# A change to a kernel

A Trainium2 kernel in raw Bass. Each change is traced through the code before it is run; then its result is given, and at the end why.

## The inputs

From the reference program:

~~~python
kernel_name = 'mk_perceiver_d2_seqx_r8_040a48'
~~~

The reference program's inputs, by name, type and shape:

~~~text
x: float32 [16, 64, 128]
ctx_1024: float32 [16, 1601, 128]
L0_xattn_wq: float32 [128, 128]
L0_xattn_bq: float32 [128]
L0_xattn_wk: float32 [128, 128]
L0_xattn_bk: float32 [128]
L0_xattn_wv: float32 [128, 128]
L0_xattn_bv: float32 [128]
L0_xattn_wo: float32 [128, 128]
L0_xattn_bo: float32 [128]
L0_attn_W_KQV: float32 [384, 128]
L0_attn_W_O: float32 [128, 128]
L0_ffn_router_w: float32 [8, 128]
L0_ffn_w1: float32 [128, 1024]
L0_ffn_w2: float32 [1024, 128]
L1_xattn_ln1_w: float32 [128]
L1_xattn_ln1_b: float32 [128]
L1_xattn_ln2_w: float32 [128]
L1_xattn_ln2_b: float32 [128]
L1_xattn_Wq: float32 [128, 1024]
L1_xattn_Wkv: float32 [128, 2048]
L1_xattn_Wo: float32 [1024, 128]
L1_attn_time_decay: float32 [16, 1]
L1_attn_time_first: float32 [16, 1]
L1_attn_time_mix: float32 [1, 1, 128]
L1_attn_Wk: float32 [128, 128]
L1_attn_Wv: float32 [128, 128]
L1_attn_Wr: float32 [128, 128]
L1_attn_Wo: float32 [128, 128]
L1_ffn_w1: float32 [128, 512]
L1_ffn_b1: float32 [512]
L1_ffn_w2: float32 [512, 128]
L1_ffn_b2: float32 [128]
~~~

## The kernel

This version passes the check below. Parts that the changes do not touch are left out, as marked.

~~~python
import math
from contextlib import ExitStack
import concourse.bass as bass
from concourse import mybir
ALU = mybir.AluOpType
ACT = mybir.ActivationFunctionType
AX_X = mybir.AxisListType.X
F32 = mybir.dt.float32
F32R = mybir.dt.float32r
U32 = mybir.dt.uint32
P = 128
D = 128
BATCH, SEQ, CTX = 16, 64, 1601
TOKENS = BATCH * SEQ
TOK_TILES = TOKENS // P
# ... lines 16 to 19 left out
FULL = CTX // P
TAIL = CTX - FULL * P
BANK = 512
# ... lines 23 to 35 left out
def quad_chunk(c, width):
    return slice(c * BANK, min((c + 1) * BANK, width))
# ... lines 38 to 71 left out
def attend(nc, g, lay, ctx):
# ... lines 73 to 76 left out
    keys, tiles = lay.keys, lay.tiles
    groups = [tiles[4 * c:4 * c + 4] for c in range(CHUNKS)]
    prob = [sb(f"prob{i}", [P, keys + 1]) for i in range(2)]
    p_hi = [sb(f"p_hi{i}", [P, len(tiles), DUO * P], F32R) for i in range(2)]
    p_lo = [sb(f"p_lo{i}", [P, len(tiles), DUO * P], F32R) for i in range(2)]
    maxima_of = (slice(0, 2 * BANK), slice(2 * BANK, 3 * BANK), slice(3 * BANK, keys))
    exps_of = (slice(0, 2 * BANK), slice(2 * BANK, keys))
# ... lines 84 to 90 left out
    score_ps = ctx.enter_context(nc.psum_tensor(tag + "score_ps", [P, CHUNKS * BANK], F32))
    turn_ps = [ctx.enter_context(nc.psum_tensor(f"{tag}turn_ps{i}", [P, BANK], F32)) for i in range(2)]
    pv_ps = ctx.enter_context(nc.psum_tensor(tag + "pv_ps", [P, BANK], F32))
    scratch = ctx.enter_context(nc.psum_tensor(tag + "scratch", [P, BANK], F32))
# ... lines 95 to 150 left out
    def _(pe):
# ... lines 152 to 159 left out
        def turn(k, kind, s, c):
# ... lines 161 to 164 left out
            for i, (rows, col) in enumerate(groups[c]):
                rows = rows if c < 3 else TAIL
                last = nc.tensor.transpose(turn_ps[c % 2][0:rows, P * i:P * i + P], prob[(s - 1) % 2][:, col:col + rows], ident)
# ... lines 168 to 179 left out
        def body(k, kind):
            for s in range(SLOTS):
# ... lines 182 to 187 left out
                for c in range(CHUNKS):
                    if before and c % 2 == 0:
                        pe.wait_ge(exp_done, (pair - 1) * 2 + c // 2 + 1)
                    cols = slice(c * BANK, min(c * BANK + BANK, keys + keys % 2))
# ... lines 192 to 228 left out
    def _(act):
# ... lines 230 to 241 left out
        def high_halves(k, kind, s, c):
# ... lines 243 to 249 left out
            else:
                last = nc.scalar.activation(p_hi[u][0:TAIL, 12:14, P * j:P * j + P], turn_ps[1][0:TAIL, 0:2 * P].rearrange("p (t q) -> p t q", t=2), ACT.Copy)
# ... lines 252 to 284 left out
    def _(dve):
# ... lines 286 to 288 left out
        def low_halves(k, s, c):
# ... lines 290 to 295 left out
            else:
                part = (slice(0, TAIL), slice(12, 14), slice(P * j, P * j + P))
                last = nc.vector.tensor_tensor(p_lo[u][part], turn_ps[1][0:TAIL, 0:2 * P].rearrange("p (t q) -> p t q", t=2),
# ... lines 299 to 356 left out
TILES_A = FULL + 1
# ... lines 358 to 383 left out
    octet, at = divmod(STEPS * n + s + 3, STEPS)
# ... lines 385 to 400 left out
def cross_attention_0(nc, g, dram):
# ... lines 402 to 404 left out
    tiles = [(P if t < FULL else TAIL, P * t) for t in range(TILES_A)]
    step_tiles = [tiles[2 * s:2 * s + 2] for s in range(STEPS)]
    widths = [min(BANK, CTX - BANK * c) for c in range(CHUNKS)]
    number, side_number = number_jobs_0(), number_sides()
    with ExitStack() as ctx:
# ... lines 410 to 412 left out
        xn = g.fold_raw[:, 0:TOK_TILES, :]
# ... lines 414 to 430 left out
        prob = [sb(f"prob{i}", [P, 2, BANK]) for i in range(3)]
# ... lines 432 to 434 left out
        st_ps = [ctx.enter_context(nc.psum_tensor(f"a_st_ps{i}", [P, 2, BANK], F32)) for i in range(2)]
        side_ps = [ctx.enter_context(nc.psum_tensor(f"a_side_ps{i}", [P, BANK], F32)) for i in range(2)]
        pv_ps = ctx.enter_context(nc.psum_tensor("a_pv_ps", [P, BANK], F32))
        scratch = ctx.enter_context(nc.psum_tensor("a_scratch", [P, BANK], F32))
        loaded, ctx_loaded, weights_loaded, rest_loaded, zeroed = (sem(n) for n in ("loaded", "ctx_loaded", "weights_loaded", "rest_loaded", "zeroed"))
        pads_set, ones_set, pv_cleared = (sem(n) for n in ("pads_set", "ones_set", "pv_cleared"))
# ... lines 441 to 485 left out
        def _(sp):
            def load_ctx(b):
                sp.dma_start(ctx_in[:, 0:FULL, :],
                             dram.ctx[b:b + 1, 0:FULL * P, :].rearrange("o (p t) d -> p (o t) d", t=FULL)).then_inc(ctx_loaded, 16)
                sp.dma_start(ctx_in[0:TAIL, FULL, :],
# ... lines 491 to 498 left out
            def stack_first_keys():
                sp.wait_ge(k_high, CHUNKS)
                sp.wait_ge(pads_set, 1)
# ... lines 502 to 581 left out
        def _(pe):
            def scores(n, s):
# ... lines 584 to 591 left out
                for i, (rows, col) in enumerate(step_tiles[s]):
                    for v in range(2):
                        last = nc.tensor.matmul(st_ps[t % 2][0:rows, i, 256 * v:256 * v + 256], stack[:, m, 2 * u + v, col:col + rows],
                                                q_bd[m][:, 2 * u + v].rearrange("p h q -> p (h q)"), start=True, stop=True)
                last.then_inc(scored, 1)
            def side_product(side):
# ... lines 598 to 607 left out
                if what == "max":
# ... lines 609 to 612 left out
                    if i < 3 * QUAD:
                        c = i % 3
                        last = of_pair(bank[:], i // 3, slice(c * BANK, c * BANK + BANK))
                    else:
                        for j in range(QUAD):
                            last = of_pair(bank[:, 66 * j:66 * j + 66], j, slice(3 * BANK, CTX + 1))
# ... lines 619 to 638 left out
            def scratch_job(job):
# ... lines 640 to 646 left out
                if what == "ctx_t":
# ... lines 648 to 650 left out
                    for i, (rows, _) in enumerate(tiles[4 * c:4 * c + 4]):
# ... lines 652 to 655 left out
                elif what == "q":
                    last = nc.tensor.matmul(scratch[0:ONES_AT], wq3[:, job[1]].rearrange("p i r -> p (i r)"), xn_t[:, BANK:2 * BANK], start=True, stop=True)
                else:
                    for i, (rows, col) in enumerate(tiles[4 * job[1]:4 * job[1] + 4]):
                        last = nc.tensor.matmul(scratch[0:rows, P * i:P * i + D], ctx_t[:, col:col + rows], wv[:], start=True, stop=True)
                last.then_inc(job_ready, 1)
            def turn_context(b, c, bank):
                for i, (rows, _) in enumerate(tiles[4 * c:4 * c + 4]):
# ... lines 664 to 668 left out
            def make_values(c):
                for i, (rows, col) in enumerate(tiles[4 * c:4 * c + 4]):
                    last = nc.tensor.matmul(value_bank(c)[0:rows, P * i:P * i + D], ctx_t[:, col:col + rows], wv[:], start=True, stop=True)
                last.then_inc(first_values, 1)
            def turn_tokens(i):
                pe.wait_ge(xn_done, i + 1)
                nc.tensor.transpose(context_bank(i // 4)[:, P * (i % 4):P * (i % 4) + P], xn[:, i, :], ident).then_inc(xn_turned, 1)
# ... lines 676 to 690 left out
            for v in range(GROUPS):
                if v >= 2:
                    pe.wait_ge(first_low[0], v - 1)
                nc.tensor.matmul(q_bank(v)[0:ONES_AT], wq3[:, v].rearrange("p i r -> p (i r)"), xn_t[:, 0:BANK], start=True, stop=True).then_inc(q_proj, 1)
# ... lines 695 to 703 left out
            pe.wait_ge(pads_set, 1)
# ... lines 705 to 740 left out
        def _(act):
# ... lines 742 to 752 left out
            def take(job):
# ... lines 754 to 767 left out
                else:
                    n, rows = (4, P) if c < 3 else (1, TAIL)
# ... lines 770 to 797 left out
            for c in range(CHUNKS):
                n, rows = (4, P) if c < 3 else (1, TAIL)
# ... lines 800 to 816 left out
        def _(dve):
            def take_side(side):
# ... lines 819 to 823 left out
                if what == "max":
# ... lines 825 to 829 left out
                    else:
                        out = chunk_max[:, :, 3]
                        rows = bank[:, 0:66 * QUAD].rearrange("p (j k) -> p j k", j=QUAD)[:, :, 0:TAIL]
# ... lines 833 to 856 left out
            def high_queries(i):
                v, cols = i % GROUPS, slice(i // GROUPS * BANK, i // GROUPS * BANK + BANK)
                nc.vector.tensor_copy(q_st[:, v, cols].bitcast(F32R), q_raw[i % 2][:]).then_inc(q_high, 1)
            def low_queries(i):
                v, cols = i % GROUPS, slice(i // GROUPS * BANK, i // GROUPS * BANK + BANK)
# ... lines 862 to 869 left out
            def normed_tokens(i):
                nc.vector.tensor_scalar(xn[:, i, :], g.x_tok[:, i, :], mean_var[:, i, 0:1], rstd[:, i:i + 1],
                                        ALU.subtract, ALU.mult).then_inc(xn_done, 1)
            def take_turned(c):
                dve.wait_ge(xn_turned, 4 * c + 4)
                nc.vector.tensor_copy(xn_t[:, c * BANK:c * BANK + BANK], context_bank(c)).then_inc(xn_t_done, 1)
# ... lines 876 to 879 left out
            nc.vector.memset(stack[0:ONES_AT, :, :, CTX:CTX + 1].bitcast(U32), 0).then_inc(pads_set, 1)
# ... lines 881 to 992 left out
def rest_of_layer_0(nc, g, dram):
# ... lines 994 to 996 left out
    with ExitStack() as ctx:
        def sb(name, shape, dt=F32):
            return ctx.enter_context(nc.sbuf_tensor("b_" + name, shape, dt))
        def two(name, shape, dt=F32):
# ... lines 1001 to 1018 left out
        best, place, place_f = sb("best", [P, 8]), sb("place", [P, 8], U32), sb("place_f", [P, 2])
# ... lines 1020 to 1030 left out
        s_ps = ctx.enter_context(nc.psum_tensor("b_s_ps", [P, 2, BANK], F32))
        h_ps = ctx.enter_context(nc.psum_tensor("b_h_ps", [P, 2, BANK], F32))
        qk_ps = ctx.enter_context(nc.psum_tensor("b_qk_ps", [P, BANK], F32))
        in_ps = ctx.enter_context(nc.psum_tensor("b_in_ps", [P, BANK], F32))
        out_ps = ctx.enter_context(nc.psum_tensor("b_out_ps", [P, BANK], F32))
        turn_ps = ctx.enter_context(nc.psum_tensor("b_turn_ps", [P, BANK], F32))
# ... lines 1037 to 1381 left out
        def _(dve):
            tt, ts, stt, reduce = nc.vector.tensor_tensor, nc.vector.tensor_scalar, nc.vector.scalar_tensor_tensor, nc.vector.tensor_reduce
            cos, sin = (g.consts[:, col:col + SEQ].unsqueeze(1).broadcast_to([P, 4, SEQ]) for col in (C_COS, C_SIN))
# ... lines 1385 to 1534 left out
def rest_of_layer_1(nc, g, dram, out):
# ... lines 1536 to 1542 left out
    with ExitStack() as ctx:
# ... lines 1544 to 1550 left out
        to_left, to_right, seen = sb("to_left", [P, 1]), sb("to_right", [P, 1]), sb("seen", [P, 1])
# ... lines 1552 to 1563 left out
        turn_ps, kr_ps, v_ps, proj_ps, turn2_ps, out_ps = (bank(n, [P, BANK], 1)[0] for n in (
# ... lines 1565 to 1849 left out
def cross_attention_1(nc, g, dram):
    LAT = FULL + 1
    KEYS = CTX + SEQ
    lay = Named()
    lay.tag, lay.keys, lay.norm_cols, lay.last_output = "c_", KEYS, BANK, True
    lay.tiles = [(P if t < FULL else TAIL, P * t) for t in range(FULL + 1)] + [(SEQ, CTX)]
    xt = [("x_t", c) for c in range(CHUNKS)]
    half = [None] * 3 + [("norm",)] + [None] * 5 + [xt[0], xt[1], ("norm",), xt[2], None, xt[3], None]
    lay.jobs = [half[:7] + [("out",)] + half[8:], half]
    with ExitStack() as ctx:
        t = Named()
        def allocate(own):
# ... lines 1862 to 1868 left out
            t.xn = sb("xn", [P, LAT + 1, D])
            t.v_hi = [sb(f"v_hi{m}", [P, LAT + 1, D], F32R) for m in range(2)]
            t.v_lo = [sb(f"v_lo{m}", [P, LAT + 1, D], F32R) for m in range(2)]
            t.x_hi = [sb(f"x_hi{m}", [P, KEYS + 1], F32R) for m in range(2)]
            t.x_lo = [sb(f"x_lo{m}", [P, KEYS + 1], F32R) for m in range(2)]
            t.q_raw = sb("q_raw", [P, HEADS * SEQ])
            t.q_hi = [sb(f"q_hi{m}", [P, HEADS * SEQ], F32R) for m in range(2)]
            t.q_lo = [sb(f"q_lo{m}", [P, HEADS * SEQ], F32R) for m in range(2)]
            t.u_t = sb("u_t", [P, HEADS, 2, SEQ])
            t.ones, t.ones_r = sb("ones", [P, P]), sb("ones_r", [P, P], F32R)
            t.rden_hi, t.rden_lo = sb("rden_hi", [P, QUAD], F32R), sb("rden_lo", [P, QUAD])
            t.diag_hi, t.diag_lo = sb("diag_hi", [P, QUAD, P], F32R), sb("diag_lo", [P, QUAD, P], F32R)
            t.rden_split = sem("rden_split")
            t.waits, t.pool_waits, t.loaded, t.ctx_loaded, t.q_loaded, t.set_up, t.stat = (sem(n) for n in ("waits", "pool_waits", "loaded", "ctx_loaded", "q_loaded", "set_up", "stat"))
            t.aggr, t.eps, t.rstd_done, t.shift_done, t.centred = (sem(n) for n in ("aggr", "eps", "rstd_done", "shift_done", "centred"))
            t.weighted, t.xn_done, t.q_split, t.pads_set, t.weights_loaded = (sem(n) for n in ("weighted", "xn_done", "q_split", "pads_set", "weights_loaded"))
            t.v_high, t.v_split = sem("v_high"), sem("v_split")
        lay.allocate = allocate
        def load_ctx(sp, b):
            sp.dma_start(t.ctx[:, 0:FULL, :],
                         dram.ctx[bass.ds(b, 1), 0:FULL * P, :].rearrange("o (p t) d -> p (o t) d", t=FULL)).then_inc(t.ctx_loaded, 16)
            sp.dma_start(t.ctx[0:TAIL, FULL, :],
                         dram.ctx[bass.ds(b, 1), FULL * P:CTX, :].rearrange("o p d -> p (o d)")).then_inc(t.ctx_loaded, 16)
        def load_q(sp, b):
            sp.dma_start(t.q_raw[:], dram.q1[bass.ds(b, 1)].rearrange("o p n -> p (o n)")).then_inc(t.q_loaded, 16)
        def sync_start(sp):
            load_ctx(sp, 0)
            load_q(sp, 0)
            sp.dma_start(t.weight[:], dram.L1_xattn_ln1_w.partition_broadcast(P)).then_inc(t.loaded, 16)
            sp.dma_start(t.bias[:], dram.L1_xattn_ln1_b.partition_broadcast(P)).then_inc(t.loaded, 16)
            sp.wait_ge(t.q_split, 2)
            load_q(sp, 1)
            sp.wait_ge(t.xn_done, CHUNKS)
            load_ctx(sp, 1)
            load_rest_1(sp, g, dram, t.weights_loaded)
        def sync_body(sp, k, kind):
            if kind != "last":
                for m in range(2):
                    b = 2 * k + m + 2
                    sp.wait_ge(t.q_split, 2 * b)
                    load_q(sp, b)
                    sp.wait_ge(t.xn_done, CHUNKS * b)
                    load_ctx(sp, b)
        lay.sync_start, lay.sync_body, lay.sync_end = sync_start, sync_body, lambda sp: sp.wait_ge(t.weights_loaded, LOADS_1)
        def split_queries(pool, b, m):
            wait_apart(pool, t.q_loaded, (b + 1) * 16, t.pool_waits)
            nc.gpsimd.tensor_copy(t.q_hi[m][:], t.q_raw[:]).then_inc(t.q_split, 1)
            pool.wait_ge(t.q_split, 2 * b + 1)
            nc.gpsimd.tensor_tensor(t.q_lo[m][:], t.q_raw[:], t.q_hi[m][:].bitcast(F32), ALU.subtract).then_inc(t.q_split, 1)
        def factors(pool, b):
            pool.wait_ge(t.eps, 2 * (b + 1))
            nc.gpsimd.tensor_tensor(t.rstd[:], t.rstd[:], t.half[:], ALU.pow).then_inc(t.rstd_done, 1)
            pool.wait_ge(t.rstd_done, b + 1)
            nc.gpsimd.tensor_tensor(t.shift[:], t.shift[:], t.rstd[:], ALU.mult).then_inc(t.shift_done, 1)
        def normed_rows(eng, ops, b, m, first, waits):
            wait_apart(eng, t.shift_done, b + 1, waits)
            for i in range(FULL + 1):
                rows = lay.tiles[i][0]
                ops.tensor_scalar(t.ctx[0:rows, i, :], t.ctx[0:rows, i, :], t.rstd[0:rows, i:i + 1], t.shift[0:rows, i:i + 1],
                                  ALU.mult, ALU.add).then_inc(t.centred, 1)
            for c in range(CHUNKS):
                n = 4 if c < 3 else 1
                rows, tiles = (P if c < 3 else TAIL), slice(4 * c, 4 * c + n)
                eng.wait_ge(t.centred, (FULL + 1) * b + 4 * c + n)
                w, bias = (v[0:rows].unsqueeze(1).broadcast_to([rows, n, D]) for v in (t.weight, t.bias))
                ops.tensor_tensor(t.ctx[0:rows, tiles, :], t.ctx[0:rows, tiles, :], w, ALU.mult).then_inc(t.weighted, 1)
                eng.wait_ge(t.weighted, CHUNKS * b + c + 1)
                if c == 0 and not (isinstance(b, int) and b == 0):
                    eng.wait_ge(lay.own.half_taken, CHUNKS * b)
                if c == 3:
                    ops.tensor_copy(t.xn[0:SEQ, LAT, :], g.lat_rows[:, bass.ds(b, 1), :].rearrange("p o d -> p (o d)"))
                ops.tensor_tensor(t.xn[0:rows, tiles, :], t.ctx[0:rows, tiles, :], bias, ALU.add).then_inc(t.xn_done, 1)
        def split_rows(eng, ops, b, m, first, waits):
            if not first:
                wait_apart(eng, lay.own.pv_done, CHUNKS * QUADS * (b - 1), waits)
            wait_apart(eng, t.xn_done, CHUNKS * (b + 1), waits)
            for c in range(CHUNKS):
                for rows, tiles in (((P, slice(4 * c, 4 * c + 4)),) if c < 3 else ((TAIL, slice(FULL, FULL + 1)), (SEQ, slice(LAT, LAT + 1)))):
                    last = ops.tensor_copy(t.v_hi[m][0:rows, tiles, :], t.xn[0:rows, tiles, :])
                last.then_inc(t.v_high, 1)
            for c in range(CHUNKS):
                eng.wait_ge(t.v_high, CHUNKS * b + c + 1)
                for rows, tiles in (((P, slice(4 * c, 4 * c + 4)),) if c < 3 else ((TAIL, slice(FULL, FULL + 1)), (SEQ, slice(LAT, LAT + 1)))):
                    last = ops.tensor_tensor(t.v_lo[m][0:rows, tiles, :], t.xn[0:rows, tiles, :], t.v_hi[m][0:rows, tiles, :].bitcast(F32), ALU.subtract)
                last.then_inc(t.v_split, 1)
        def pool_start(pool):
            nc.gpsimd.memset(t.half[:], -0.5).then_inc(t.set_up, 1)
            nc.gpsimd.memset(t.ones[:], 1.0).then_inc(t.set_up, 1)
            pool.wait_ge(t.set_up, 2)
            nc.gpsimd.tensor_copy(t.ones_r[:], t.ones[:]).then_inc(t.set_up, 1)
            factors(pool, 0)
            split_queries(pool, 0, 0)
            split_rows(pool, nc.gpsimd, 0, 0, True, t.pool_waits)
        def pool_prepare(pool, k, kind, m):
            b = 2 * k + m + 1
            first = kind == "first" and m == 0
            if not first:
                pool.wait_ge(lay.own.scores_ready, (b - 1) * PAIRS * CHUNKS)
            split_queries(pool, b, (m + 1) % 2)
            factors(pool, b)
            normed_rows(pool, nc.gpsimd, b, (m + 1) % 2, first, t.pool_waits)
        def pool_split(pool, k, kind, m):
            split_rows(pool, nc.gpsimd, 2 * k + m + 1, (m + 1) % 2, kind == "first" and m == 0, t.pool_waits)
# ... lines 1972 to 1978 stand in the diff
                c = what[1]
# ... lines 1980 to 1986 stand in the diff
            pe.wait_ge(own.pv_taken, 4 * k)
            for h in range(HEADS):
                last = nc.tensor.matmul(own.scratch[:, 0:D], t.u_t[:, h], g.wvo[:, h, :], start=(h == 0), stop=(h == HEADS - 1))
            return last
        def pe_operands_ready(pe, k, kind, m, u):
            if u == 0:
                pe.wait_ge(t.q_split, 2 * (2 * k + m) + 2)
                pe.wait_ge(lay.own.scratch_free, CHUNKS if kind == "first" and m == 0 else
                           lay.own.number_after(k, kind, PAIRS * m - 2, "b"))
        def pe_values_ready(pe, b):
            pe.wait_ge(t.v_split, CHUNKS * (b + 1))
# ... lines 1998 to 2004 stand in the diff
                last = nc.tensor.matmul(out, v_hi, lay.own.p_lo[u][0:rows, i, :], start=False, stop=(i == LAT))
            return last
        lay.pe_start, lay.pe_job = pe_start, pe_job
        def split_diag(pool, q, rden, ident, diag_done):
            wait_apart(pool, lay.own.rden_done, q + 1, t.pool_waits)
            nc.gpsimd.tensor_copy(t.rden_hi[:], rden[:]).then_inc(t.rden_split, 1)
            pool.wait_ge(t.rden_split, 2 * q + 1)
            nc.gpsimd.tensor_tensor(t.rden_lo[:], rden[:], t.rden_hi[:].bitcast(F32), ALU.subtract).then_inc(t.rden_split, 1)
            pool.wait_ge(t.rden_split, 2 * q + 2)
            for out, part in ((t.diag_hi, t.rden_hi[:].bitcast(F32)), (t.diag_lo, t.rden_lo[:])):
                last = nc.gpsimd.tensor_tensor(out[:], ident.unsqueeze(1).broadcast_to([P, QUAD, P]),
                                               part.unsqueeze(2).broadcast_to([P, QUAD, P]), ALU.mult)
            last.then_inc(diag_done, 1)
        def pe_norm(pe, diag):
            nc.tensor.matmul(lay.own.scratch[:], t.ones_r[:], t.diag_hi[:].rearrange("p j q -> p (j q)"), start=True, stop=False)
            return nc.tensor.matmul(lay.own.scratch[:], t.ones_r[:], t.diag_lo[:].rearrange("p j q -> p (j q)"), start=False, stop=True)
        lay.pe_norm, lay.split_diag = pe_norm, split_diag
        lay.pe_operands_ready, lay.pe_values = pe_operands_ready, pe_values
        def score_passes(m, u, j):
            cols = slice(P * (QUAD * u + j), P * (QUAD * u + j) + P)
            return [(t.q_hi[m][:, cols], t.x_hi[m]), (t.q_hi[m][:, cols], t.x_lo[m]), (t.q_lo[m][:, cols], t.x_hi[m])]
        lay.score_passes = score_passes
        def act_take(act, what, m):
            if what[0] == "x_t":
                cols = quad_chunk(what[1], KEYS)
                nc.scalar.activation(t.x_hi[m][:, cols], lay.own.scratch[:, 0:cols.stop - cols.start], ACT.Copy).then_inc(lay.own.half_taken, 1)
        lay.act_start, lay.act_take = (lambda act: None), act_take
        def x_low(dve, c, b, m):
            cols = quad_chunk(c, KEYS)
            dve.wait_ge(lay.own.half_taken, CHUNKS * b + c + 1)
            nc.vector.tensor_tensor(t.x_lo[m][:, cols], lay.own.scratch[:, 0:cols.stop - cols.start], t.x_hi[m][:, cols].bitcast(F32),
                                    ALU.subtract).then_inc(lay.own.scratch_free, 1)
        def add_output(dve, tile):
            row = g.x_tok[:, bass.ds(tile, 1), :].rearrange("p o d -> p (o d)")
            nc.vector.tensor_tensor(row, lay.own.scratch[:, 0:D], row, ALU.add).then_inc(lay.own.scratch_free, 1)
        def dve_take(dve, entry, base, k, kind, s):
            what, n = entry
            if what[0] == "x_t":
                x_low(dve, what[1], 2 * k + s // PAIRS + 1, (s // PAIRS + 1) % 2)
            elif what[0] == "out":
                dve.wait_ge(lay.own.scratch_ready, base + n + 1)
                add_output(dve, k - 1)
        def statistics(dve, b, i):
            if i == 0:
                dve.wait_ge(t.ctx_loaded, (b + 1) * 32)
            rows = lay.tiles[i][0]
            nc.vector.bn_stats(t.stats[0:rows, i, :], t.ctx[0:rows, i, :]).then_inc(t.stat, 1)
        def means(dve, b, tiles):
            wait_apart(dve, t.stat, (FULL + 1) * b + tiles[-1] + 1, t.waits)
            for i in tiles:
                rows = lay.tiles[i][0]
                nc.vector.bn_aggr(t.mean_var[0:rows, i, :], t.stats[0:rows, i, :]).then_inc(t.aggr, 1)
            if tiles[-1] == FULL:
                dve.wait_ge(t.aggr, (FULL + 1) * (b + 1))
                if not (isinstance(b, int) and b == 0):
                    dve.wait_ge(t.xn_done, CHUNKS * b)
                nc.vector.tensor_scalar(t.rstd[:], t.mean_var[:, :, 1], LN_EPS, None, ALU.add).then_inc(t.eps, 1)
                nc.vector.tensor_scalar(t.shift[:], t.mean_var[:, :, 0], -1.0, None, ALU.mult).then_inc(t.eps, 1)
        def dve_start(dve):
# ... lines 2064 to 2070 stand in the diff
            dve.wait_ge(t.loaded, 32)
            normed_rows(dve, nc.vector, 0, 0, True, t.waits)
            for c in range(CHUNKS):
                x_low(dve, c, 0, 0)
        def dve_between(dve, k, kind, s, c):
            m, n = divmod(s, PAIRS)
            if n < 3 and not (kind == "last" and m == 1):
                statistics(dve, 2 * k + m + 1, 4 * n + c)
        def dve_extra(dve, k, kind, s):
            m, n = divmod(s, PAIRS)
            if n < 3 and not (kind == "last" and m == 1):
                b = 2 * k + m + 1
                for i in range(4 * n + 3, 4 * n + 4 + n // 2):
                    statistics(dve, b, i)
                means(dve, b, list(range(4 * n, 4 * n + 4 + n // 2)))
        def dve_finish(dve, q, i, k):
            own = lay.own
            m, u = i // QUADS % 2, i % QUADS
            if i == 0 and not (isinstance(k, int) and k == 0):
                dve.wait_ge(own.scratch_ready, own.number_after(k, "mid" if not isinstance(k, int) else "last", 5, "a"))
            nc.vector.tensor_tensor(t.u_t[:, 8 * u:8 * u + 8, m, :], own.pv_ps[:].rearrange("p (h q) -> p h q", h=8),
                                    own.norm[:].rearrange("p (h q) -> p h q", h=8), ALU.mult).then_inc(own.pv_taken, 1)
        def dve_end(dve):
            own = lay.own
            n = own.base("last", BODIES - 1) + len(own.table["last"]) + 2
            dve.wait_ge(own.scratch_ready, n)
            add_output(dve, BODIES - 1)
        lay.dve_start, lay.dve_take, lay.dve_finish, lay.dve_extra, lay.dve_end = dve_start, dve_take, dve_finish, dve_extra, dve_end
        lay.dve_between = dve_between
        attend(nc, g, lay, ctx)
def constant_columns():
    import numpy as np
    p = np.arange(P)
    c = np.zeros((P, C_END), np.float32)
    c[:, C_IDENT:C_IDENT + P] = np.eye(P)
    r = np.arange(32)
    c[:, C_PAIRROWS:C_PAIRROWS + 32] = (p[:, None] // SEQ == r[None] // E0) & (r[None] < 2 * E0)
    c[:, C_HEADROWS:C_HEADROWS + 8] = (p[:, None] % 64) // E0 == np.arange(8)[None]
    c[:, C_CAUSAL:C_CAUSAL + SEQ] = np.where(np.arange(SEQ)[None] <= p[:, None] % SEQ, 0.0, -1e30)
    freq = (1.0 / 10000.0 ** (np.arange(0, E0, 2, dtype=np.float32) / E0)).astype(np.float32)
    angle = np.arange(SEQ, dtype=np.float32)[None] * freq[(p % E0) // 2][:, None]
    c[:, C_COS:C_COS + SEQ] = np.cos(angle)
    c[:, C_SIN:C_SIN + SEQ] = np.sin(angle) * np.where(p % 2 == 0, -1.0, 1.0)[:, None]
    c[:, C_IOTA:C_IOTA + 8] = np.arange(8)[None]
    c[:, C_SEQSTART:C_SEQSTART + SEQ + 1] = (np.arange(SEQ + 1) > 0)[None]
    c[:, C_QUADROWS:C_QUADROWS + 4] = p[:, None] % 32 // E0 == np.arange(4)[None]
    c[:, C_GROUPROWS:C_GROUPROWS + 4] = p[:, None] // 32 == np.arange(4)[None]
    c[:, C_DENROW:C_DENROW + P] = p[:, None] == p[None] // 32 * 32 + 2 * E0
    c[:, C_HALFROWS:C_HALFROWS + 2] = p[:, None] % 32 // E0 == np.arange(2)[None]
    return c
def build(nc, tensors, consts, out):
    dram = Named()
    dram.x, dram.ctx, dram.consts = tensors["x"], tensors["ctx_1024"], consts
    dram.L0_xattn_wq, dram.L0_xattn_bq, dram.L0_xattn_wk, dram.L0_xattn_bk = (
        tensors["L0_xattn_wq"], tensors["L0_xattn_bq"], tensors["L0_xattn_wk"], tensors["L0_xattn_bk"])
    dram.L0_xattn_wv, dram.L0_xattn_bv, dram.L0_xattn_wo, dram.L0_xattn_bo = (
        tensors["L0_xattn_wv"], tensors["L0_xattn_bv"], tensors["L0_xattn_wo"], tensors["L0_xattn_bo"])
    dram.L0_attn_W_KQV, dram.L0_attn_W_O = (
        tensors["L0_attn_W_KQV"], tensors["L0_attn_W_O"])
    dram.L0_ffn_router_w, dram.L0_ffn_w1, dram.L0_ffn_w2 = (
        tensors["L0_ffn_router_w"], tensors["L0_ffn_w1"], tensors["L0_ffn_w2"])
    dram.L1_xattn_ln1_w, dram.L1_xattn_ln1_b, dram.L1_xattn_ln2_w, dram.L1_xattn_ln2_b = (
        tensors["L1_xattn_ln1_w"], tensors["L1_xattn_ln1_b"], tensors["L1_xattn_ln2_w"], tensors["L1_xattn_ln2_b"])
    dram.L1_xattn_Wq, dram.L1_xattn_Wkv, dram.L1_xattn_Wo = (
        tensors["L1_xattn_Wq"], tensors["L1_xattn_Wkv"], tensors["L1_xattn_Wo"])
    dram.L1_attn_time_decay, dram.L1_attn_time_first, dram.L1_attn_time_mix, dram.L1_attn_Wk = (
        tensors["L1_attn_time_decay"], tensors["L1_attn_time_first"], tensors["L1_attn_time_mix"], tensors["L1_attn_Wk"])
    dram.L1_attn_Wv, dram.L1_attn_Wr, dram.L1_attn_Wo = (
        tensors["L1_attn_Wv"], tensors["L1_attn_Wr"], tensors["L1_attn_Wo"])
    dram.L1_ffn_w1, dram.L1_ffn_b1, dram.L1_ffn_w2, dram.L1_ffn_b2 = (
        tensors["L1_ffn_w1"], tensors["L1_ffn_b1"], tensors["L1_ffn_w2"], tensors["L1_ffn_b2"])
    dram.q1 = nc.dram_tensor("absorbed_queries", (BATCH, P, HEADS * SEQ), F32, kind="Internal").ap()
    with ExitStack() as kept:
        def sb(name, shape):
            return kept.enter_context(nc.sbuf_tensor(name, shape, F32))
        g = Named()
        g.x_tok = sb("x_tok", [P, TOK_TILES, D])
        g.consts = sb("consts", [P, C_END])
        g.lat_rows = sb("lat_rows", [SEQ, BATCH, D])
        g.wvo = sb("wvo", [P, HEADS, D])
# ... lines 2151 to 2182 left out
~~~

## The check

Each version is built for the chip and then run in the instruction-level simulator with its race detector on. The run must end, and the outputs must be finite and agree with the reference within bounds. A version can fail by a data race, a semaphore race, a deadlock, NaN or inf, wrong values, a read of memory that it has not written, or a refusal by the build. The simulator fills memory that was never written with NaN and refuses most reads of bytes that still belong to an earlier tile.

## Change 1, to the kernel above

~~~diff
--- before.py
+++ after.py
@@ -1972,7 +1972,7 @@
         lay.pool_start, lay.pool_prepare, lay.pool_split = pool_start, pool_prepare, pool_split
         def pe_start(pe):
             pe.wait_ge(t.set_up, 3)
-            pe.wait_ge(t.pads_set, 4)
+            pe.wait_ge(t.pads_set, 10)
         def pe_job(pe, what, m, kind, k, s):
             own = lay.own
             if what[0] == "x_t":
@@ -1980,7 +1980,7 @@
                 b = 0 if kind == "start" else 2 * k + m + 1
                 pe.wait_ge(t.xn_done, CHUNKS * b + c + 1)
                 for i, (rows, col) in enumerate(lay.tiles[4 * c:4 * c + 4]):
-                    c0 = col - BANK * c
+                    c0, rows = col - BANK * c, (rows if 4 * c + i < LAT else TAIL)
                     last = nc.tensor.transpose(own.scratch[:, c0:c0 + rows], t.xn[0:rows, 4 * c + i, :],
                                                g.consts[0:rows, C_IDENT:C_IDENT + rows])
                 return last
@@ -1998,7 +1998,7 @@
         lay.pe_values_ready = pe_values_ready
         def pe_values(pe, m, u, tiles):
             for i in tiles:
-                rows = lay.tiles[i][0]
+                rows = lay.tiles[i][0] if i < LAT else TAIL
                 out, v_hi, v_lo = lay.own.pv_ps[:, DUO * P * u:DUO * P * u + DUO * P], t.v_hi[m][0:rows, i, :], t.v_lo[m][0:rows, i, :]
                 nc.tensor.matmul(out, v_lo, lay.own.p_hi[u][0:rows, i, :], start=(i == 0), stop=False)
                 nc.tensor.matmul(out, v_hi, lay.own.p_hi[u][0:rows, i, :], start=False, stop=False)
@@ -2064,7 +2064,10 @@
             for v in t.x_hi + t.x_lo:
                 nc.vector.memset(v[:, KEYS:KEYS + 1].bitcast(U32), 0).then_inc(t.pads_set, 1)
             nc.vector.memset(t.mean_var[:], 0.0).then_inc(t.pads_set, 1)
-            dve.wait_ge(t.pads_set, 5)
+            nc.vector.memset(t.xn[SEQ:TAIL, LAT, :], 0.0).then_inc(t.pads_set, 1)
+            for v in t.v_hi + t.v_lo:
+                nc.vector.memset(v[SEQ:TAIL, LAT, :].bitcast(U32), 0).then_inc(t.pads_set, 1)
+            dve.wait_ge(t.pads_set, 10)
             for i in range(FULL + 1):
                 statistics(dve, 0, i)
             means(dve, 0, list(range(FULL + 1)))
~~~

### Trace

1. The diff, in order.
- Hunk 1, `pe_start`: the PE wait on `t.pads_set` goes from 4 to 10.
- Hunk 2, `pe_job`: tile `LAT` is transposed with `TAIL` rows. It reads `t.xn[0:65, 13, :]` and a 65×65 identity, and writes the PSUM bank `own.scratch`.
- Hunk 3, `pe_values`: tile `LAT` contracts over `TAIL` rows of `v_hi`, `v_lo`, `p_hi`, `p_lo` into `pv_ps`.
- Hunk 4, `dve_start`: five new memsets on partitions `SEQ:TAIL` of tile `LAT` in `xn`, `v_hi[0..1]`, `v_lo[0..1]`. The DVE wait goes from 5 to 10.

2. Constants. FULL = 1601 // 128 = 12, TAIL = 65, LAT = 13, SEQ = 64, KEYS = 1665. Tile 12 is (65, 1536) and tile 13 is (64, 1601). `SEQ:TAIL` is partition 64 alone.

3. Can `pads_set` reach 10? The increments are 4 (`x_hi + x_lo`), 1 (`mean_var`), 1 (`xn`) and 4 (`v_hi + v_lo`), which total 10. All come from DVE and precede its own wait. Both waits name the final count, so they pass only when all ten memsets have completed. No printed line waits on this `t.pads_set` at another value; `attend` has lines left out. No deadlock arises here.

4. Are the memsets legal? Each is a DVE write to SBUF starting at partition 64, a quadrant start, with 128 four-byte elements. `xn` is F32. The F32R tensors are written through `.bitcast(U32)`, 4 bytes to 4 bytes at aligned offsets. A memset has no SBUF input, so the two-input quadrant hang of the Trainium skill's "VectorE: DVE Perf Modes" has no first instruction here. The neighbours on DVE write other tensors or other partitions, and the wait to 10 precedes `statistics`.

5. Does another writer touch partition 64 of tile 13? `normed_rows` writes `t.xn[0:SEQ, LAT, :]`, partitions 0 to 63. `split_rows` writes `(SEQ, slice(LAT, LAT + 1))`, also 0 to 63. GpSimd therefore never touches the zeroed row, and it stays zero for every batch. Its only reader is PE, which has passed `pe.wait_ge(t.pads_set, 10)`.

6. Hunk 2 by hand.
- c = 0 and c = 2: tiles 0–3 and 8–11 are below 13, so nothing changes.
- c = 3, i = 0: tile 12, c0 = 0, columns 0:65.
- c = 3, i = 1: tile 13, c0 = 1601 − 1536 = 65, columns 65:130, formerly 65:129.

Column 129 lies inside the 512-column bank and holds the transposed zero row. The readers use `quad_chunk(3, KEYS)` = 1536:1665, so they read `scratch[:, 0:129]` and never column 129. Columns 65 to 128 get the same values as before. The pairing rule in the Trainium skill's "PSUM — Partial Sum Buffer" concerns 1- and 2-byte transposes, and this one is fp32. The identity slice stays within 128 columns. The write is the same instruction on the same bank under the same waits.

7. Hunk 3: are rows 0:65 of `p_hi[u][:, 13]` and `p_lo[u][:, 13]` written? ACT writes `p_hi[u][0:TAIL, 12:14, P * j:P * j + P]`, and DVE writes the same part of `p_lo`. Row 64 of tile 13 is thus written for each j. The lines that order `pe_values` after these writes are left out. They already cover the instructions that supply rows 0:64 of that tile, and row 64 comes from those same instructions.

8. What does row 64 hold? `turn` sets `rows = rows if c < 3 else TAIL` and transposes `prob[:, 1601:1666]`. Row 64 is `prob` column 1665, the pad of the `keys + 1` columns. The score columns run to `keys + keys % 2` = 1666, but `exps_of` ends at `keys` = 1665, so the exponentials do not fill the pad. Is the pad NaN, so that 0 × NaN reaches `pv_ps`? The line that sets it is left out. In the passing version the pad already enters a PE transpose, an ACT copy and a DVE subtraction on every slot, under a check that fails on unwritten reads and on NaN on the way. That points to a finite value, but the printed lines do not prove it. A finite value times the zero rows of `v_hi` and `v_lo` adds exactly 0.

9. Is the 65-row float32r matmul legal? The contraction starts at partition 0 on both operands, and their counts agree at 65. The output stays 128 partitions by `DUO * P` columns, so the quadrants written are unchanged. The flags are untouched: `start=(i == 0)`, `stop=(i == LAT)`. The Trainium skill does not say whether a float32r operand zeroed through a U32 view is refused; bit pattern 0 is 0.0 in either view. No allocation grows.

10. Weighing. The semaphore counts agree, every new SBUF read has a writer, and the added product term is zero. The riskiest new access is the PE read of `v_hi`/`v_lo[m][64, 13, :]` against `p_hi`/`p_lo` row 64. It is closed by the memsets with `pe.wait_ge(t.pads_set, 10)` and by the `0:TAIL, 12:14` writes. The possible faults, in order, are a NaN from the `prob` pad (E) and then a build refusal (H); neither follows from a printed line. The version is expected to pass.

Verdict before the run: it passes the check (chance of passing: 85 in 100).

### Result

The version passed the check. It also gave the right result on a Trainium2 chip.

## Why change 1 passed

A near version failed with a data race:

~~~text
RaceCondition: Serialization hazard (Pool instruction with Q7 core 4 writing SBUF partitions 64-79 then Pool instruction with Q7 core 0 writing SBUF partitions 64-79): the earlier instruction is Pool instruction #143 and engine Pool is only synchronized with Pool instructions through #141 when the current instruction issues; two Q7 cores both reading, or both writing, the same 16 SBUF partitions at the same time can corrupt data and hang the Pool engine (seen on trn2 hardware). Make the Pool engine wait for the earlier instruction's completion before it issues the current one.
Earlier instruction:
[cut]
~~~

From that version to this one:

~~~diff
--- before.py
+++ after.py
@@ -1955,8 +1955,5 @@
             nc.gpsimd.memset(t.half[:], -0.5).then_inc(t.set_up, 1)
             nc.gpsimd.memset(t.ones[:], 1.0).then_inc(t.set_up, 1)
-            nc.gpsimd.memset(t.xn[SEQ:TAIL, LAT, :], 0.0).then_inc(t.set_up, 1)
-            for v in t.v_hi + t.v_lo:
-                nc.gpsimd.memset(v[SEQ:TAIL, LAT, :].bitcast(F32), 0.0).then_inc(t.set_up, 1)
-            pool.wait_ge(t.set_up, 7)
+            pool.wait_ge(t.set_up, 2)
             nc.gpsimd.tensor_copy(t.ones_r[:], t.ones[:]).then_inc(t.set_up, 1)
             factors(pool, 0)
@@ -1975,6 +1972,6 @@
         lay.pool_start, lay.pool_prepare, lay.pool_split = pool_start, pool_prepare, pool_split
         def pe_start(pe):
-            pe.wait_ge(t.set_up, 8)
-            pe.wait_ge(t.pads_set, 4)
+            pe.wait_ge(t.set_up, 3)
+            pe.wait_ge(t.pads_set, 10)
         def pe_job(pe, what, m, kind, k, s):
             own = lay.own
@@ -2068,5 +2065,8 @@
                 nc.vector.memset(v[:, KEYS:KEYS + 1].bitcast(U32), 0).then_inc(t.pads_set, 1)
             nc.vector.memset(t.mean_var[:], 0.0).then_inc(t.pads_set, 1)
-            dve.wait_ge(t.pads_set, 5)
+            nc.vector.memset(t.xn[SEQ:TAIL, LAT, :], 0.0).then_inc(t.pads_set, 1)
+            for v in t.v_hi + t.v_lo:
+                nc.vector.memset(v[SEQ:TAIL, LAT, :].bitcast(U32), 0).then_inc(t.pads_set, 1)
+            dve.wait_ge(t.pads_set, 10)
             for i in range(FULL + 1):
                 statistics(dve, 0, i)
~~~

The fragile place is the five memsets on `SEQ:TAIL`, which is partition 64 alone. The change issues them on VectorE, counts them on `t.pads_set` (4 + 1 + 1 + 4 = 10), and holds TensorE at `pe.wait_ge(t.pads_set, 10)`. GpSimd writes tile `LAT` only on `0:SEQ`, so that row stays zero.

The near version issued the same five memsets (the float32r ones through an F32 view) through `nc.gpsimd.memset`, directly after `nc.gpsimd.memset(t.ones[:], 1.0)` and before `pool.wait_ge(t.set_up, 7)`. The deciding rule comes from the message: two Q7 cores must not both write the same 16 partitions at once, whatever bytes they address. Cores count from the operand's start partition. An operand starting at 0 gives partitions 64-79 to core 4 (4 × 16 = 64), and one starting at 64 gives them to core 0. The later instruction, on core 0, thus starts at partition 64, as the five memsets that the diff takes off GpSimd do. The exact pair is likely the `t.ones` memset (#143) and the `t.xn` memset; the printed part of the message does not name them. The Trainium skill's "GPSIMD Engine Reference" states that consecutive Pool instructions are no barrier between cores.

The `t.half` and `t.ones` memsets also stand unseparated in the passing version. Both cover their whole tensor from partition 0, so one core serves each 16 partitions in both.

The trace in hindsight. Steps 3 to 5 decided it: the count of 10, the VectorE memsets starting at partition 64, and no other printed writer of that row.

Step 7 rested on left-out waits before `pe_values`. Step 8 rested on the left-out line that sets `prob` column 1665 and inferred a finite value. The pass settles both for the check, and the chip run gave the right result. The build settles the doubt of step 9 about float32r operands zeroed through a U32 view. The trace checked the memsets' neighbours on VectorE but did not note that the choice of engine was what avoided the Q7 core hazard.

To carry over. When a change adds a write that starts at a nonzero partition, check which engine issues it.
